# A change to a kernel

A Trainium2 kernel in raw Bass for eight cores. Each change is traced through the code before it is run; then its result is given, and at the end why.

## The inputs

From the reference program:

~~~python
kernel_name = 'mk_xattn_ffn_d2_seqx_r8_2c94a7'
~~~

The reference program's inputs, by name, type and shape, before any split over the cores:

~~~text
x: float32 [32, 128, 128]
ctx_1024: float32 [32, 128, 128]
L0_xattn_Wq: float32 [128, 128]
L0_xattn_bq: float32 [128]
L0_xattn_Wk: float32 [128, 128]
L0_xattn_bk: float32 [128]
L0_xattn_Wv: float32 [128, 128]
L0_xattn_bv: float32 [128]
L0_xattn_Wo: float32 [128, 128]
L0_xattn_bo: float32 [128]
L0_ffn_clip_x: float32 [1]
L0_ffn_clip_down: float32 [1]
L0_ffn_w_gate: float32 [352, 128]
L0_ffn_w_up: float32 [352, 128]
L0_ffn_w_down: float32 [128, 352]
L1_xattn_Wq: float32 [128, 128]
L1_xattn_Wk: float32 [128, 128]
L1_xattn_Wv: float32 [128, 128]
L1_xattn_bv: float32 [128]
L1_xattn_Wo: float32 [128, 128]
L1_xattn_bo: float32 [128]
L1_ffn_gate_w: float32 [16, 128]
L1_ffn_expert_bias: float32 [16]
L1_ffn_w1: float32 [16, 128, 128]
L1_ffn_w2: float32 [16, 128, 128]
L1_ffn_w3: float32 [16, 128, 128]
L1_ffn_sw1: float32 [128, 128]
L1_ffn_sw2: float32 [128, 128]
L1_ffn_sw3: float32 [128, 128]
~~~

## The kernel

This version passes the check below. Parts that the changes do not touch are left out, as marked.

~~~python
from contextlib import ExitStack, contextmanager
import concourse.bass as bass
from concourse import mybir
F32 = mybir.dt.float32
F16 = mybir.dt.float16
BF16 = mybir.dt.bfloat16
ALU = mybir.AluOpType
ACT = mybir.ActivationFunctionType
AX = mybir.AxisListType
P = 128
B = 32
S = 128
D = 128
H = 16
DK = D // H
HG = 4
NG = H // HG
CB = 4
CT = CB * S
# ... lines 20 to 22 left out
OB = B // CORES
NT = B * S
INNER = 352
ROWS = [128, 128, 96]
NI = len(ROWS)
E = 16
TOPK = 4
R = HG * DK
MROW = 3 * R
VW = DK + 1
SCALE = float(DK) ** -0.5
MSCALE = 1024.0
EPS = 1e-5
QMAX = 127.0
# ... lines 37 to 43 stand in the diff
    deepest = max(lag for lag, _ in stages)
    for n in range(count + deepest):
        for lag, stage in stages:
            if 0 <= n - lag < count:
                stage(n - lag, (n - lag) % 2)
def build(nc, x, ctxT, w, consts, outT):
    ds = bass.ds
    with ExitStack() as top:
        def sb(name, shape, dt=F32):
            return top.enter_context(nc.sbuf_tensor(name, shape, dt))
        def sem(name):
            return top.enter_context(nc.semaphore(name))
        X = sb("X", [P, B, D])
# ... lines 57 to 65 left out
        identf = packed[:, 0:P]
# ... lines 67 to 75 left out
        onesf = sb("onesf", [P, P])
        bor = sb("bor", [1, 2, D])
        BVW = sb("BVW", [P, 2, D])
        BO = sb("BO", [P, 2, D])
        HL = sb("HL", [P, 2, 4, CT], F16)
        KD = sb("KD", [P, 2, HG, CT], F16)
        QDW = sb("QDW", [P, 2, NG * HG * CT // 2])
        QD = [QDW[:, u, :].bitcast(F16).rearrange("p (g h t) -> p g h t", g=NG, h=HG) for u in range(2)]
        KPB = sb("KPB", [P, 2, NG, CT], F16)
        KP = [KPB[:, u] for u in range(2)]
        VR = sb("VR", [P, 3, CB, H, VW])
        HOWN = sb("HOWN", [P, NI, CT])
# ... lines 88 to 97 stand in the diff
            nc.vector.tensor_copy(MEAN[:, :], moments[:, b:b + CB, 0])
            nc.vector.tensor_scalar(VAR[:, :], moments[:, b:b + CB, 1], EPS, None, ALU.add).then_inc(step, 1)
            dve.wait_ge(step, 2)
            nc.vector.tensor_tensor(NWS[:, :], RSTD[:, :], RSTD[:, :], ALU.mult).then_inc(step, 1)
            dve.wait_ge(step, 3)
            nc.vector.tensor_tensor(NWS[:, :], NWS[:, :], VAR[:, :], ALU.mult).then_inc(step, 1)
            dve.wait_ge(step, 4)
            nc.vector.tensor_scalar(NWS[:, :], NWS[:, :], -0.5, 1.5, ALU.mult, ALU.add).then_inc(step, 1)
            dve.wait_ge(step, 5)
            nc.vector.tensor_tensor(RSTD[:, :], NWS[:, :], RSTD[:, :], ALU.mult).then_inc(step, 1)
# ... lines 108 to 114 left out
        def k_stores(scratch, u):
            rows = scratch.rearrange("(m n d) t -> m d n t", n=3, d=DK)
            return [(rows[:, :, n, :], HL[:, u, part, :]) for n, part in ((0, k_hi), (2, k_hi), (1, k_lo))]
        def q_stores(scratch, u):
            rows = scratch.rearrange("(m n d) t -> m d n t", n=3, d=DK)
            return [(rows[:, :, n, :], HL[:, u, part, :]) for n, part in ((0, q_hi), (1, q_hi), (2, q_lo))]
# ... lines 121 to 126 left out
        K_PIECE, V_PIECE, XT_PIECE, Q_PIECE = range(4)
# ... lines 128 to 130 left out
        def layer(L):
# ... lines 132 to 136 left out
            if first:
                PIECES = [(4 * c + p - (5 if c else 9), c, p) for c in range(chunks) for p in range(4)]
                PIECES += [(4 * chunks + p - 5, chunks, p) for p in (K_PIECE, V_PIECE)]
            else:
                PIECES = [(-2, 0, XT_PIECE), (-1, 0, Q_PIECE)]
            order = {(c, p): n for n, (_, c, p) in enumerate(PIECES)}
# ... lines 143 to 164 left out
            with ExitStack() as own:
                def osb(name, shape, dt=F32):
                    return own.enter_context(nc.sbuf_tensor(f"{name}{L}", shape, dt))
# ... lines 168 to 176 left out
                if first:
# ... lines 178 to 183 left out
                    spread, last_root = sem("k_spread"), sem("last_root")
# ... lines 185 to 187 left out
                piece_mm, kept, low = (sem(f"{n}_{t}") for n in ("piece_mm", "piece_kept", "low_made"))
                stored_q = [sem(f"q_stored{u}_{t}") for u in range(2)]
                prob_in = [sem(f"probs_operands_loaded{u}_{t}") for u in range(2)]
                s_mm, maxed = sem(f"scores_ready_{t}"), sem(f"maxima_taken_{t}")
                m_turned, m_kept = sem(f"maxima_turned_{t}"), sem(f"maxima_kept_{t}")
                m_in = [sem(f"maxima_row_loaded{u}_{t}") for u in range(2)]
# ... lines 194 to 208 left out
                with nc.Block() as block:
                    @block.sync
                    def _(sp):
                        def load_ctx(c):
                            if c >= 2:
                                sp.wait_ge(piece_mm, order[c - 2, V_PIECE] + 1)
                            col = c % NC
                            sp.dma_start(CX[:, c % 2, :], ctxT[:, col * CT:(col + 1) * CT]).then_inc(cx_in[c % 2], 16)
                        def store(c, piece, stores, done):
                            sp.wait_ge(kept, order[c, piece] + 1)
                            for n, (dst, src) in enumerate(stores):
                                if n == len(stores) - 1:
                                    sp.wait_ge(low, low_order[c, piece] + 1)
                                sp.dma_start(dst, src).then_inc(done, 16)
# ... lines 223 to 226 left out
                        def load_k(c):
                            u = q_slot(c)
                            sp.wait_ge(stored_k[u], 48 * (c // 2 + 1))
                            if c < 2:
                                sp.wait_ge(rows_set[c], 1)
                            else:
                                sp.wait_ge(st_mm, ((c - 1) * CB) * NG)
                            for dst, src in k_loads(k_scratch[u], u):
                                sp.dma_start(dst, src).then_inc(prob_in[u], 16)
                        def load_q(c):
                            u = q_slot(c)
                            sp.wait_ge(stored_q[u], 48 * (c // 2 + 1))
                            if first and c < 2:
                                sp.wait_ge(zeroed[c], 1)
                            elif first:
                                sp.wait_ge(st_mm, ((c - 1) * CB) * NG)
                            for dst, src in q_loads(q_scratch[u], u):
                                sp.dma_start(dst, src).then_inc(prob_in[u], 16)
                        def store_maxima(b):
                            u, tok = q_slot(b // CB), slice(b % CB * S, (b % CB + 1) * S)
                            sp.wait_ge(m_kept, b + 1)
# ... lines 248 to 255 left out
                        for s in range(START, LAST):
# ... lines 257 to 273 left out
                            if first and 0 <= s - 8 < len(ffn_loads):
                                dst, src = ffn_loads[s - 8]
                                sp.dma_start(dst, src).then_inc(ffn_in, 16)
                        if first:
                            load_k(chunks)
                            u = q_slot(chunks)
                            sp.wait_ge(prob_in[u], 16 * (NPROB * (chunks // 2) + 1))
                    @block.gpsimd
                    def _(pool):
                        count = [0]
                        def link(ins):
                            count[0] += 1
                            ins.then_inc(pstep, 1)
                            pool.wait_ge(pstep, count[0])
                        def normalise(which, moments, aggregated, c, out, done):
                            b = slice(c * CB, (c + 1) * CB)
                            full = [P, CB, D]
# ... lines 291 to 301 left out
                            nc.gpsimd.tensor_tensor(out, out, r.unsqueeze(2).to_broadcast(full), ALU.mult).then_inc(done, 1)
                        def normalise_in(c):
                            if c >= 2:
                                pool.wait_ge(piece_mm, order[c - 2, XT_PIECE] + 1)
# ... lines 306 to 309 left out
                        def add_bias(c):
# ... lines 311 to 314 left out
                            nc.gpsimd.tensor_tensor(xs, xs, BO[:, L, :].unsqueeze(1).to_broadcast([P, CB, D]),
                                                    ALU.add).then_inc(biased, 1)
                        def split_weights(n):
# ... lines 318 to 322 left out
                            nc.gpsimd.tensor_tensor(lo, w_raw[:, :], hi, ALU.subtract).then_inc(w_split, 1)
                        def load_weights(n):
# ... lines 325 to 328 left out
                            pool.dma_start(raw[:, 0:E, :], w[a]).then_inc(w_in, 16)
                            pool.dma_start(raw[:, E, :], w[b]).then_inc(w_in, 16)
                        if first:
                            prepare_pool(pool, root)
                            for s in range(START, LAST + 3):
                                if s == -3:
                                    nc.gpsimd.memset(QDW[:, 1, :], 0.0).then_inc(zeroed[1], 1)
# ... lines 336 to 352 left out
                    def _(pe):
                        def piece(c, p):
# ... lines 355 to 357 left out
                            if not first or n >= 4 and (c, p) != (1, V_PIECE):
                                wait(pe, kept, n)
                                wait(pe, low, sum(order[cp] < n for cp in LOWS))
                            if first and (c, p) == (1, V_PIECE):
                                pe.wait_ge(kept, order[0, XT_PIECE] + 1)
# ... lines 363 to 374 left out
                            if p == Q_PIECE:
                                pe.wait_ge(kept, order[c, XT_PIECE] + 1)
# ... lines 377 to 511 left out
                    def _(act):
                        def keep_piece(c, p):
# ... lines 514 to 519 left out
                            if p in (K_PIECE, Q_PIECE):
                                part, bias = (k_hi, 1) if p == K_PIECE else (q_hi, 0)
# ... lines 522 to 539 left out
                        def probs(b, g):
                            act.wait_ge(st_mm, b * NG + g + 1)
                            wait(act, pv, b * NG + g - 3)
                            nc.scalar.activation(PT[:, g, :], bank[2 + g % 2], ACT.Exp, scale=SCALE).then_inc(exped, 1)
                        def keep_maxima(b):
                            act.wait_ge(m_turned, b + 1)
                            wait(act, m_in[b % 2], 16 * (b // 2))
                            nc.scalar.mul(MT[:, b % 2, :], bank[6][0:H, 0:S], -1.0 / MSCALE).then_inc(m_kept, 1)
                        def keep_out_T(b):
                            act.wait_ge(pv, b * NG + NG)
                            wait(act, turned, b - 1)
                            nc.scalar.copy(OT[:, b % 2, :], bank[4]).then_inc(ot_kept, 1)
                        def keep_out_F(b):
                            act.wait_ge(of_turned, b + 1)
                            wait(act, proj, b - 1)
                            nc.scalar.copy(OF[:, b % 2, :], bank[7][:, 0:S]).then_inc(of_kept, 1)
# ... lines 556 to 562 left out
                        for s in range(START, LAST):
# ... lines 564 to 580 left out
                            if first and s == 2:
                                act.wait_ge(biases_mm, 1)
                                nc.scalar.copy(BO[:, :, :], bank[7][:, 0:2 * D]).then_inc(biases_made, 1)
                                act.wait_ge(clips_in, 16 * len(clip_loads))
                                nc.scalar.activation(SIG[:, :], clips[:, :], ACT.Exp, scale=-1.0).then_inc(expd, 1)
# ... lines 586 to 592 left out
                    def _(dve):
                        def stats_in(b):
                            if b % CB == 0:
                                dve.wait_ge(x_in[b // CB], 16)
                            nc.vector.bn_stats(STATS[:, 0, b, :], X[:, b, :]).then_inc(st0, 1)
# ... lines 598 to 600 left out
                        def make_low(c, p):
                            weights = 1 if not first or c == chunks else 0
                            u = q_slot(c)
                            part, bias = (k_hi, 1) if p == K_PIECE else (q_hi, 0)
                            dve.wait_ge(kept, order[c, p] + 1)
                            nc.vector.scalar_tensor_tensor(HL[:, u, part + 1, :], piece_bank(c, p), bqk[:, weights, bias:bias + 1],
                                                           HL[:, u, part, :], ALU.add, ALU.subtract).then_inc(low, 1)
                        def spread_k(c):
                            u = q_slot(c)
                            dve.wait_ge(kept, order[c, K_PIECE] + 1)
# ... lines 611 to 615 left out
                            ins.then_inc(spread, 1)
                        def normalise(b):
# ... lines 618 to 620 left out
                            nc.vector.reciprocal(REC[:, b % 2, :].unsqueeze(2), out[:, :, DK:DK + 1]).then_inc(recd, 1)
                            dve.wait_ge(recd, b + 1)
                            nc.vector.tensor_tensor(OQ[:, b % 2, :].rearrange("p (h d) -> p h d", d=DK), out[:, :, 0:DK],
                                                    REC[:, b % 2, :].unsqueeze(2).to_broadcast([P, H, DK]),
                                                    ALU.mult).then_inc(normed, 1)
                        def maxima(b, half):
# ... lines 627 to 630 left out
                            nc.vector.tensor_reduce(M[:, b % 2, 2 * HG * half:2 * HG * (half + 1)],
                                                    PS[:, at:at + 1024].rearrange("p (h t) -> p h t", t=S),
                                                    AX.X, ALU.max).then_inc(maxed, 1)
                        def residual(b):
# ... lines 635 to 637 left out
                            nc.vector.tensor_tensor(X[:, b, :], bank[7][:, S:S + D], X[:, b, :], ALU.add).then_inc(added, 1)
                        def stats_out(b):
                            dve.wait_ge(added, b + 1)
                            nc.vector.bn_stats(STATS[:, 1, b, :], X[:, b, :]).then_inc(st1, 1)
# ... lines 642 to 748 left out
        def prepare_vector(dve):
# ... lines 750 to 752 left out
            nc.vector.memset(onesf[:, :], 1.0).then_inc(const_made, 1)
# ... lines 754 to 777 left out
        def ffn_weights_vector(dve):
            count = [0]
            def link(ins):
                count[0] += 1
                ins.then_inc(chain, 1)
            def linked():
                dve.wait_ge(chain, count[0])
            def largest():
                dve.wait_ge(ffn_in, 16 * len(ffn_loads))
                dve.wait_ge(padded, 1)
                link(nc.vector.tensor_reduce(SW[:, 0:2 * NI], WR[:, :, :], AX.X, ALU.max, apply_absolute_value=True))
            def largest_down():
                link(nc.vector.tensor_reduce(SW[:, 2 * NI:], WDR[:, :], AX.X, ALU.max, apply_absolute_value=True))
            def scales():
                linked()
                link(nc.vector.tensor_scalar(SW[:, :], SW[:, :], 1.0 / QMAX, None, ALU.mult))
            def inverses():
                linked()
                link(nc.vector.reciprocal(ISW[:, :], SW[:, :]))
            def round_tiles(k):
                def stage():
                    linked()
                    for m in range(k * NI, (k + 1) * NI):
                        rows = WR[0:ROWS[m % NI], m, :]
                        ins = nc.vector.tensor_scalar(rows, rows, ISW[0:ROWS[m % NI], m:m + 1], MAGIC, ALU.mult, ALU.add)
                    link(ins)
                return stage
            def round_down():
                link(nc.vector.tensor_scalar(WDR[:, :], WDR[:, :], ISW[:, 2 * NI:], MAGIC, ALU.mult, ALU.add))
            def clip_tiles():
                linked()
                nc.vector.tensor_scalar(WR[:, :, :], WR[:, :, :], MAGIC, QMAX, ALU.subtract, ALU.min).then_inc(quantised, 1)
            def clip_down():
# ... lines 811 to 826 stand in the diff
            def sigmoid():
# ... lines 828 to 834 stand in the diff
                for i, rows in enumerate(ROWS):
                    nc.tensor.transpose(bank[k][:, P * i:P * i + rows], WR[0:rows, NI * k + i, :], identf[0:rows, 0:rows])
            for i, rows in enumerate(ROWS):
                out = bank[i][:, INNER:INNER + D] if i < NI - 1 else bank[5][0:rows, 0:D]
                nc.tensor.transpose(out, WDR[:, P * i:P * i + rows], identf)
            pe.wait_ge(sd_made, 1)
            nc.tensor.matmul(bank[5][:, D:2 * D], onesf[:, :], sd_diag[:, :], start=True, stop=True).then_inc(w_turned, 1)
        def ffn_weights_act(act):
            act.wait_ge(w_turned, 1)
            for k in range(2):
                nc.scalar.copy(WGT[:, k, :], bank[k][:, 0:INNER])
                nc.scalar.copy(WDT[:, k, :], bank[k][:, INNER:INNER + D])
            nc.scalar.copy(WDT[0:ROWS[-1], NI - 1, :], bank[5][0:ROWS[-1], 0:D])
            nc.scalar.copy(SDB[:, :], bank[5][:, D:2 * D])
        def ffn():
            LAST_TILE = NI - 1
            TURN, MUL = 1, 2
            RING = 4
            up_bank = bank[2:2 + RING]
            with ExitStack() as own:
                def osb(name, shape, dt=F32):
                    return own.enter_context(nc.sbuf_tensor(name, shape, dt))
                QX = osb("QX", [P, 2, CB, D])
                XQ = osb("XQ", [P, 2, CT], BF16)
                SL = osb("SL", [P, RING, CT])
# ... lines 860 to 871 left out
                gate_mm, up_mm, silu = sem("gate_mm"), sem("up_mm"), sem("silu_done")
                hid, hid_last, up_kept = sem("hidden_made"), sem("hidden_last_made"), sem("up_last_kept")
                maxed = sem("hidden_maxed")
                h_rounded, h_clipped, h_ints = sem("h_rounded"), sem("h_clipped"), sem("h_integers")
                h_last, down, step = sem("h_last_integers"), sem("down_mm"), sem("ffn_step")
                def hidden_of(n):
                    return HOWN[:, :, :] if n < OWN else HS[:, n % 2]
                def product_done(eng, m):
                    if m >= 0:
# ... lines 881 to 883 left out
                        else:
                            eng.wait_ge(hid, n * LAST_TILE + i + 1)
# ... lines 886 to 895 left out
                with nc.Block() as block:
                    @block.vector
                    def _(dve):
                        count = [0]
                        def link(ins):
                            count[0] += 1
                            ins.then_inc(step, 1)
                            dve.wait_ge(step, count[0])
# ... lines 904 to 911 left out
                        def product(n, i):
                            m = n * NI + i
                            dve.wait_ge(up_mm, m + 1)
                            dve.wait_ge(silu, m + 1)
                            nc.vector.tensor_tensor(hidden_of(n)[:, i, :], up_bank[m % RING], SL[:, m % RING, :],
                                                    ALU.mult).then_inc(hid, 1)
                        def maxima(n):
                            dve.wait_ge(hid, (n + 1) * LAST_TILE)
# ... lines 920 to 926 left out
                        nc.vector.tensor_reduce(AMX[:, 0, 0:1], CMX[:, :], AX.X, ALU.max).then_inc(x_max, 1)
# ... lines 928 to 931 left out
                        nc.vector.tensor_scalar(SWX[:, :], SW[:, 0:2 * NI], SACT[:, 0:1], None, ALU.mult).then_inc(x_scale, 1)
# ... lines 933 to 945 left out
                        nc.vector.tensor_reduce(AMX[:, 1, 0:1], CMS[:, :], AX.X, ALU.max).then_inc(h_max, 1)
# ... lines 947 to 955 left out
                        nc.vector.tensor_scalar(HQ[0:rows, LAST_TILE, :], last, MAGIC, None, ALU.subtract).then_inc(h_last, 1)
# ... lines 957 to 960 left out
                        dve.wait_ge(down, 1)
# ... lines 962 to 973 left out
                    def _(pool):
                        def clip(n):
                            if n:
                                pool.wait_ge(rounded, n + 1)
                                nc.gpsimd.tensor_scalar(QX[:, n % 2], QX[:, n % 2], MAGIC + QMAX, MAGIC - QMAX - 1.0,
                                                        ALU.min, ALU.max).then_inc(quant, 1)
                        def product(n):
                            m = n * NI + LAST_TILE
                            pool.wait_ge(up_kept, n + 1)
                            if n >= OWN + 2:
                                pool.wait_ge(maxed, n - 1)
                            rows = ROWS[LAST_TILE]
                            nc.gpsimd.tensor_tensor(hidden_of(n)[0:rows, LAST_TILE, :], UL[0:rows, n % 2, :],
                                                    SL[0:rows, m % RING, :], ALU.mult).then_inc(hid_last, 1)
                        chunks_staged([(0, clip), (MUL, product)])
                    @block.tensor
                    def _(pe):
                        def whole_amax(which, part, whole):
                            pe.wait_ge(part, 1)
                            nc.tensor.transpose(amax_bank[0:1, 0:P], AMX[:, which, 0:1], identf).then_inc(amax_row, 1)
# ... lines 994 to 1006 left out
                        def gate_up(*which):
                            def stage(n):
                                for i in which:
                                    m, rows = n * NI + i, ROWS[i]
                                    if i == 0:
                                        pe.wait_ge(xq, n + 1)
                                    if m >= 2:
                                        pe.wait_ge(silu, m - 1)
                                    nc.tensor.matmul(bank[m % 2][0:rows, :], WGT[:, 0, P * i:P * i + rows], XQ[:, n % 2, :],
                                                     start=True, stop=True).then_inc(gate_mm, 1)
                                    up_read(pe, m - RING)
                                    nc.tensor.matmul(up_bank[m % RING][0:rows, :], WGT[:, 1, P * i:P * i + rows],
                                                     XQ[:, n % 2, :], start=True, stop=True).then_inc(up_mm, 1)
                            return stage
# ... lines 1021 to 1025 left out
                        pe.wait_ge(silu, NC * NI)
# ... lines 1027 to 1036 left out
                        ins.then_inc(down, 1)
                        warm(WARM_DOWN)
                    @block.scalar
                    def _(act):
                        def round_input(n):
                            if n >= 2:
                                act.wait_ge(turned, n - 1)
                            xn = XOWN[:, :, :] if n < OWN else X[:, n * CB:(n + 1) * CB, :]
                            nc.scalar.activation(QX[:, n % 2], xn, ACT.Copy, bias=MAGIC, scale=INV[:, 0:1]).then_inc(rounded, 1)
                        def integers(n):
                            act.wait_ge(turned, n + 1)
                            if n >= 2:
                                act.wait_ge(up_mm, (n - 1) * NI)
                            nc.scalar.activation(XQ[:, n % 2, :], bank[6 + n % 2], ACT.Copy, bias=-MAGIC).then_inc(xq, 1)
                        def gate_silu(*which):
                            def stage(n):
                                for i in which:
                                    m, rows = n * NI + i, ROWS[i]
                                    act.wait_ge(gate_mm, m + 1)
                                    product_done(act, m - RING)
                                    nc.scalar.activation(SL[0:rows, m % RING, :], bank[m % 2][0:rows, :], ACT.Silu,
                                                         scale=SWX[0:rows, i:i + 1]).then_inc(silu, 1)
                                    if i == LAST_TILE:
                                        act.wait_ge(up_mm, m + 1)
                                        product_done(act, m - 2 * NI)
                                        nc.scalar.copy(UL[0:rows, n % 2, :], up_bank[m % RING][0:rows, :]).then_inc(up_kept, 1)
                            return stage
                        nc.scalar.activation(RS[:, 0:1], onesf[:, 0:1], ACT.Silu)
                        act.wait_ge(x_scale, 1)
                        chunks_staged([(0, round_input), (MUL, gate_silu(0, 1)), (TURN, integers), (MUL, gate_silu(2))])
                        act.wait_ge(h_scale, 1)
                        for i in range(LAST_TILE):
                            nc.scalar.activation(HOWN[:, i, :], HOWN[:, i, :], ACT.Copy, bias=MAGIC,
                                                 scale=RS[:, i:i + 1]).then_inc(h_rounded, 1)
                        for i in range(LAST_TILE):
                            act.wait_ge(h_clipped, i + 1)
                            nc.scalar.activation(HQ[:, i, :], HOWN[:, i, :], ACT.Copy, bias=-MAGIC).then_inc(h_ints, 1)
        W1, W3, W2 = ([part[:, n * n_w:(n + 1) * n_w].rearrange("p (e i) -> p e i", i=D) for part in (w_hi, w_lo)]
                      for n in range(3))
        def moe():
            TOK = OB * S
# ... lines 1078 to 1085 stand in the diff
                def osb(name, shape, dt=F32):
                    return own.enter_context(nc.sbuf_tensor(name, shape, dt))
                XN = osb("XNR", [P, OB, D])
                XT = osb("XTR", [P, TOK])
                XH, XL = osb("XHR", [P, TOK], F16), osb("XLR", [P, TOK], F16)
                T8 = osb("T8", [P, OB, 8])
# ... lines 1092 to 1115 stand in the diff
                    else:
                        eng.wait_ge(hid_lo_last, j + 1 - POOL_LOWS)
# ... lines 1118 to 1123 stand in the diff
                            nc.tensor.matmul(out, weights[0][:, e, :], hi, start=first, stop=False, skip_group_check=True)
                            nc.tensor.matmul(out, weights[0][:, e, :], lo, start=False, stop=False, skip_group_check=True)
# ... lines 1126 to 1181 stand in the diff
                            down_mm(j)
                    @block.scalar
# ... lines 1184 to 1210 stand in the diff
                            make_hi(j)
                        act.wait_ge(down, EN)
                        nc.scalar.copy(YT[:, :], ybank[:, :]).then_inc(yk, 1)
                        act.wait_ge(yk, 1)
                        act.dma_start(outT, YT[:, :]).then_inc(stored, 16)
                        act.wait_ge(stored, 16)
                    @block.gpsimd
                    def _(pool):
                        own_power(pool, root)
                        for j in range(POOL_LOWS):
                            pool.wait_ge(hid_hi, j + 1)
                            if j >= SLOTS:
                                pool.wait_ge(down, j - SLOTS + 1)
                            make_low(nc.gpsimd, j).then_inc(hid_lo, 1)
                    @block.vector
                    def _(dve):
                        count = [0]
                        def link(ins):
                            count[0] += 1
                            ins.then_inc(chain, 1)
                            dve.wait_ge(chain, count[0])
                        def make_product(j):
                            dve.wait_ge(up_mm, j + 1)
# ... lines 1234 to 1240 stand in the diff
                            if j >= SLOTS:
                                low_made(dve, j - SLOTS)
# ... lines 1243 to 1251 stand in the diff
                        for b in range(OB):
                            nc.vector.tensor_scalar(XN[:, b, :], X[:, b, :], MEAN[:, b:b + 1], RSTD[:, b:b + 1],
                                                    ALU.subtract, ALU.mult).then_inc(xn, 1)
# ... lines 1255 to 1263 stand in the diff
                        link(nc.vector.memset(T8[:, :, TOPK:], -BIG))
                        for b in range(OB):
                            ins = nc.vector.match_replace(CUT[:, b, :], T8[:, b, :], BI[:, b, :], BIG)
                        link(ins)
                        link(nc.vector.tensor_tensor(ABOVE[:, :, :], CUT[:, :, 0:E], BI[:, :, 0:E], ALU.is_equal))
                        link(nc.vector.scalar_tensor_tensor(SC[:, :, :], ABOVE[:, :, :], -BIG, RAW[:, :, :],
                                                            ALU.mult, ALU.add))
                        link(nc.vector.tensor_reduce(CNT[:, :], SC[:, :, :], AX.X, ALU.max))
                        nc.vector.tensor_tensor(SC[:, :, :], SC[:, :, :], CNT[:, :].unsqueeze(2).to_broadcast(full),
                                                ALU.subtract).then_inc(ex, 1)
                        make_product(0)
# ... lines 1275 to 1288 stand in the diff
                                make_product(j + AHEAD)
                        for j in range(POOL_LOWS, EN):
                            dve.wait_ge(hid_hi, j + 1)
                            dve.wait_ge(down, j - SLOTS + 1)
# ... lines 1293 to 1298 stand in the diff
        moe()
def kernel(**inputs):
    import ml_dtypes
    import numpy as np
    import concourse.bacc as bacc
    from concourse.bass_utils import run_bass_kernel_spmd
    a = {k: np.asarray(v) for k, v in inputs.items()}
    i = np.arange(S)
    hidden = i[:, None] <= i[None, :]
# ... lines 1308 to 1315 left out
    shared = {
# ... lines 1317 to 1319 left out
        "clip_x": a["L0_ffn_clip_x"], "clip_down": a["L0_ffn_clip_down"],
# ... lines 1321 to 1328 left out
    for core in range(CORES):
# ... lines 1330 to 1343 left out
~~~

## The check

Each version is built for the chip and then run in the instruction-level simulator with its race detector on. The run must end, and the outputs must be finite and agree with the reference within bounds. A version can fail by a data race, a semaphore race, a deadlock, NaN or inf, wrong values, a read of memory that it has not written, or a refusal by the build. The simulator fills memory that was never written with NaN and refuses most reads of bytes that still belong to an earlier tile. The race detector takes semaphore waits and drains, with what follows from them, as order. Queue order serves between TensorE's matmuls and transposes, except in the row-tile case below; on another engine it does not order a compute instruction's write after an earlier compute instruction's read, whatever the distance. It also counts as data races, when nothing orders them, two engines on one PSUM bank and 32-partition quadrant, reads included; two matmuls from different row tiles of one tiling mode into one bank and quadrant; and two Pool instructions in which different Q7 cores both read or both write the same 16 partitions, the cores being counted from each operand's start partition. A wait on an engine's compute instruction covers its earlier compute instructions. Most reads of SBUF or PSUM bytes last written under another tensor's name are refused, padding included.

## Change 1, to the kernel above

~~~diff
--- before.py
+++ after.py
@@ -37,7 +37,6 @@
 PACKED = P + 8 * D + 6 + HG
 MAGIC = 12582912.0
 BIG = 1e30
-LOSCALE = 2048.0
 def span(n, size):
     return slice(n * size, (n + 1) * size) if isinstance(n, int) else bass.ds(n * size, size)
 def pipeline(stages, count):
@@ -88,10 +87,8 @@
         EXPERTS = E + 1
         n_w = EXPERTS * D
         w_hi, w_lo = (sb(f"experts_{part}", [P, 3 * n_w], F16) for part in ("hi", "lo"))
-        SEL = sb("SEL", [2 * E, E, P], F16)
         GW = sb("GW", [P, E])
         EB = sb("EB", [P, E])
-        sel_col = sb("sel_col", [2 * E, E])
         PS = top.enter_context(nc.psum_tensor("PS", [P, 8 * 512], F32))
         bank = [PS[:, n * 512:(n + 1) * 512] for n in range(8)]
         def chunk_root(dve, moments, b, step):
@@ -811,16 +808,6 @@
                 nc.vector.tensor_scalar(WDR[:, :], WDR[:, :], MAGIC, QMAX, ALU.subtract, ALU.min).then_inc(quantised, 1)
             def diagonal():
                 nc.vector.tensor_scalar(sd_diag[:, :], identf, SW[:, 2 * NI:], None, ALU.mult).then_inc(sd_made, 1)
-            def select_columns():
-                link(nc.vector.scalar_tensor_tensor(sel_col[:, :], identf[0:2 * E, E:2 * E], 1.0 / LOSCALE,
-                                                    identf[0:2 * E, 0:E], ALU.mult, ALU.add))
-            def select(part):
-                def stage():
-                    if part == 0:
-                        linked()
-                    e = slice(part * E // 2, (part + 1) * E // 2)
-                    nc.vector.tensor_copy(SEL[:, e, :], sel_col[:, e].unsqueeze(2).to_broadcast([2 * E, E // 2, P]))
-                return stage
             def sigmoid_sum():
                 dve.wait_ge(expd, 1)
                 link(nc.vector.tensor_scalar(SIG[:, :], SIG[:, :], 1.0, None, ALU.add))
@@ -828,7 +815,7 @@
                 linked()
                 link(nc.vector.reciprocal(SIG[:, :], SIG[:, :]))
             return [largest, largest_down, scales, inverses, round_tiles(0), round_tiles(1), round_down, clip_tiles,
-                    clip_down, diagonal, select_columns, select(0), select(1), sigmoid_sum, sigmoid]
+                    clip_down, diagonal, sigmoid_sum, sigmoid]
         def ffn_weights_tensor(pe):
             pe.wait_ge(quantised, 2)
             for k in range(2):
@@ -1078,8 +1065,11 @@
             EN = E + 1
             SHARED = E
             order = [SHARED] + list(range(E))
-            AHEAD = 3
+            AHEAD = 8
             RING = AHEAD + 2
+            BEFORE_GATES = 5
+            GATE_LOADS = ((0, 1), (1, 4), (4, 8), (8, 12), (12, 16))
+            BANKS = 3
             SLOTS = 4
             POOL_LOWS = EN - 2
             with ExitStack() as own:
@@ -1092,24 +1082,27 @@
                 RAW, ABOVE, EQ, SC = (osb(n, [P, OB, E]) for n in ("RAW", "ABOVE", "EQ", "SC"))
                 BI, CUT = osb("BI", [P, OB, E + TOPK]), osb("CUT", [P, OB, E + TOPK])
                 CNT = osb("CNT", [P, OB])
-                GH = osb("GH", [P, OB, E], F16)
-                GP = osb("GP", [P, OB, 2 * E])
-                GT = osb("GT", [2 * E, TOK], F16)
-                SL = osb("SLE", [P, 2, TOK])
+                GT = osb("GT", [E, TOK])
+                GB = QDW[:, :, :].rearrange("p u (e t) -> p (u e) t", t=TOK)
+                SL = osb("SLE", [P, BANKS, TOK])
                 HU = osb("HU", [P, RING, TOK])
                 HE = osb("HE", [P, SLOTS, TOK])
                 HH, HL = (osb(n, [P, SLOTS, TOK], F16) for n in ("HH", "HLE"))
                 YT = osb("YT", [P, TOK])
                 xn, turned, x_kept, x_hi, x_lo = (sem(f"m_{n}") for n in ("normed", "turned", "xt_kept", "x_hi", "x_lo"))
                 logits, chain, ex = sem("m_logits"), sem("router_chain"), sem("router_exp")
+                logits_kept = sem("m_logits_kept")
                 gates, g_turned, g_kept = sem("gates"), sem("gates_turned"), sem("gates_kept")
-                gate_mm, up_mm, spread, down = sem("e_gate_mm"), sem("e_up_mm"), sem("gates_spread"), sem("e_down_mm")
+                gate_mm, up_mm, down = sem("e_gate_mm"), sem("e_up_mm"), sem("e_down_mm")
+                gates_out = sem("gates_stored")
+                gates_in = [sem(f"gates_loaded{n}") for n in range(len(GATE_LOADS))]
                 silu, product, hid = sem("e_silu"), sem("e_product"), sem("e_hidden")
                 hid_hi, hid_lo, hid_lo_last = sem("e_hidden_hi"), sem("e_hidden_lo"), sem("e_hidden_lo_last")
                 yk, stored = sem("y_kept"), sem("out_stored")
                 root = sem("own_root_moe")
                 full = [P, OB, E]
-                ybank, gbanks, rbank = bank[4], (bank[5], bank[6]), bank[7]
+                gate_bank, up_bank = (bank[0], bank[1], bank[5]), (bank[2], bank[3], bank[6])
+                ybank, rbank = bank[4], bank[7]
                 def low_made(eng, j):
                     if j < POOL_LOWS:
                         eng.wait_ge(hid_lo, j + 1)
@@ -1118,6 +1111,13 @@
                 def make_low(engine, j):
                     return engine.tensor_tensor(HL[:, j % SLOTS, :], HE[:, j % SLOTS, :], HH[:, j % SLOTS, :], ALU.subtract)
                 with nc.Block() as block:
+                    @block.sync
+                    def _(sp):
+                        sp.wait_ge(g_kept, 1)
+                        sp.dma_start(gate_scratch, GT[:, :]).then_inc(gates_out, 16)
+                        sp.wait_ge(gates_out, 16)
+                        for n, (a, b) in enumerate(GATE_LOADS):
+                            sp.dma_start(GB[:, a:b, :], gate_scratch[a:b].partition_broadcast(P)).then_inc(gates_in[n], 16)
                     @block.tensor
                     def _(pe):
                         def split_product(out, weights, e, hi, lo, first, last):
@@ -1126,56 +1126,44 @@
                             return nc.tensor.matmul(out, weights[1][:, e, :], hi, start=False, stop=last,
                                                     skip_group_check=True)
                         def gate_up(j):
-                            k, e = j % 2, order[j]
-                            if j >= 2:
-                                pe.wait_ge(silu, j - 1)
-                            split_product(bank[k][:, :], W1, e, XH[:, :], XL[:, :], True, True).then_inc(gate_mm, 1)
-                            if j >= 2:
-                                pe.wait_ge(product, j - 1)
-                            split_product(bank[2 + k][:, :], W3, e, XH[:, :], XL[:, :], True, True).then_inc(up_mm, 1)
-                        def spread_gates(j):
-                            e = order[j]
-                            if e == SHARED:
-                                return
-                            if j == 1:
-                                pe.wait_ge(g_kept, 1)
-                            if j >= 3:
-                                pe.wait_ge(hid, j - 1)
-                            nc.tensor.matmul(gbanks[j % 2][:, :], SEL[:, e, :], GT[:, :],
-                                             start=True, stop=True).then_inc(spread, 1)
+                            k, e = j % BANKS, order[j]
+                            if j >= BANKS:
+                                pe.wait_ge(silu, j - BANKS + 1)
+                            split_product(gate_bank[k], W1, e, XH[:, :], XL[:, :], True, True).then_inc(gate_mm, 1)
+                            if j >= BANKS:
+                                pe.wait_ge(product, j - BANKS + 1)
+                            split_product(up_bank[k], W3, e, XH[:, :], XL[:, :], True, True).then_inc(up_mm, 1)
                         def down_mm(j):
                             k = j % SLOTS
                             low_made(pe, j)
-                            ins = split_product(ybank[:, :], W2, order[j], HH[:, k, :], HL[:, k, :], j == 0, j == EN - 1)
-                            ins.then_inc(down, 1)
-                            if j == 0:
-                                for b in range(OB):
-                                    nc.tensor.matmul(ybank[:, b * S:(b + 1) * S], X[:, b, :], identf, start=False,
-                                                     stop=False, skip_group_check=True)
+                            split_product(ybank, W2, order[j], HH[:, k, :], HL[:, k, :], False, j == EN - 1).then_inc(down, 1)
                         warm(WARM_MOE)
+                        for b in range(OB):
+                            nc.tensor.matmul(ybank[:, b * S:(b + 1) * S], X[:, b, :], identf, start=True,
+                                             stop=False, skip_group_check=True)
                         for b in range(OB):
                             pe.wait_ge(xn, b + 1)
                             ins = nc.tensor.transpose(rbank[:, b * S:(b + 1) * S], XN[:, b, :], identf)
                         ins.then_inc(turned, 1)
+                        pe.wait_ge(x_lo, 1)
+                        gate_up(0)
                         pe.wait_ge(x_kept, 1)
                         for b in range(OB):
-                            ins = nc.tensor.matmul(gbanks[0][:, b * E:(b + 1) * E], XT[:, b * S:(b + 1) * S], GW[:, :],
+                            ins = nc.tensor.matmul(gate_bank[1][:, b * E:(b + 1) * E], XT[:, b * S:(b + 1) * S], GW[:, :],
                                                    start=True, stop=True)
                         ins.then_inc(logits, 1)
-                        pe.wait_ge(x_lo, 1)
-                        for j in range(AHEAD):
+                        pe.wait_ge(logits_kept, 2)
+                        for j in range(1, BEFORE_GATES):
                             gate_up(j)
                         pe.wait_ge(gates, 1)
                         for b in range(OB):
-                            ins = nc.tensor.transpose(rbank[0:2 * E, b * S:(b + 1) * S], GP[:, b, :], identf)
+                            ins = nc.tensor.transpose(rbank[0:E, b * S:(b + 1) * S], EQ[:, b, :], identf)
                         ins.then_inc(g_turned, 1)
+                        for j in range(BEFORE_GATES, AHEAD):
+                            gate_up(j)
                         for j in range(EN):
                             if j + AHEAD < EN:
                                 gate_up(j + AHEAD)
-                            if j < EN - 1:
-                                spread_gates(j)
-                            if j == EN - 2:
-                                spread_gates(EN - 1)
                             if j >= 2:
                                 down_mm(j - 2)
                         for j in (EN - 2, EN - 1):
@@ -1184,27 +1172,28 @@
                     def _(act):
                         def make_silu(j):
                             act.wait_ge(gate_mm, j + 1)
-                            if j >= 2:
-                                act.wait_ge(product, j - 1)
-                            nc.scalar.activation(SL[:, j % 2, :], bank[j % 2][:, :], ACT.Silu).then_inc(silu, 1)
+                            if j >= BANKS:
+                                act.wait_ge(product, j - BANKS + 1)
+                            nc.scalar.activation(SL[:, j % BANKS, :], gate_bank[j % BANKS], ACT.Silu).then_inc(silu, 1)
                         def make_hi(j):
                             act.wait_ge(hid, j + 1)
                             if j >= SLOTS:
                                 act.wait_ge(down, j - SLOTS + 1)
                             nc.scalar.copy(HH[:, j % SLOTS, :], HE[:, j % SLOTS, :]).then_inc(hid_hi, 1)
+                        nc.scalar.activation(YT[:, 0:1], onesf[:, 0:1], ACT.Silu)
                         act.wait_ge(turned, 1)
+                        nc.scalar.copy(XH[:, :], rbank[:, :]).then_inc(x_hi, 1)
                         nc.scalar.copy(XT[:, :], rbank[:, :]).then_inc(x_kept, 1)
-                        act.wait_ge(x_kept, 1)
-                        nc.scalar.copy(XH[:, :], rbank[:, :]).then_inc(x_hi, 1)
-                        nc.scalar.activation(YT[:, 0:1], XT[:, 0:1], ACT.Silu)
                         make_silu(0)
-                        nc.scalar.activation(YT[:, 1:2], XT[:, 0:1], ACT.Exp)
+                        nc.scalar.activation(YT[:, 1:2], onesf[:, 0:1], ACT.Exp)
                         act.wait_ge(ex, 1)
                         nc.scalar.activation(EQ[:, :, :], SC[:, :, :], ACT.Exp).then_inc(ex, 1)
-                        make_silu(1)
-                        make_silu(2)
+                        for j in range(1, BEFORE_GATES):
+                            make_silu(j)
                         act.wait_ge(g_turned, 1)
-                        nc.scalar.copy(GT[:, :], rbank[0:2 * E, :]).then_inc(g_kept, 1)
+                        nc.scalar.copy(GT[:, :], rbank[0:E, :]).then_inc(g_kept, 1)
+                        for j in range(BEFORE_GATES, AHEAD):
+                            make_silu(j)
                         for j in range(EN):
                             if j + AHEAD < EN:
                                 make_silu(j + AHEAD)
@@ -1234,7 +1223,7 @@
                             dve.wait_ge(silu, j + 1)
                             if j >= RING:
                                 dve.wait_ge(hid, j - RING + 1)
-                            nc.vector.tensor_tensor(HU[:, j % RING, :], bank[2 + j % 2][:, :], SL[:, j % 2, :],
+                            nc.vector.tensor_tensor(HU[:, j % RING, :], up_bank[j % BANKS], SL[:, j % BANKS, :],
                                                     ALU.mult).then_inc(product, 1)
                         def gate(j):
                             dve.wait_ge(product, j + 1)
@@ -1243,9 +1232,10 @@
                             if order[j] == SHARED:
                                 ins = nc.vector.tensor_copy(HE[:, j % SLOTS, :], HU[:, j % RING, :])
                             else:
-                                dve.wait_ge(spread, j)
+                                e = order[j]
+                                dve.wait_ge(gates_in[sum(b <= e for _, b in GATE_LOADS)], 16)
                                 ins = nc.vector.tensor_tensor(HE[:, j % SLOTS, :], HU[:, j % RING, :],
-                                                              gbanks[j % 2][:, :], ALU.mult)
+                                                              GB[:, e, :], ALU.mult)
                             ins.then_inc(hid, 1)
                         nc.vector.memset(BI[:, :, E:], -BIG)
                         chunk_root(dve, MV1, 0, root)
@@ -1255,9 +1245,10 @@
                         dve.wait_ge(x_hi, 1)
                         nc.vector.tensor_tensor(XL[:, :], rbank[:, :], XH[:, :], ALU.subtract).then_inc(x_lo, 1)
                         dve.wait_ge(logits, 1)
-                        nc.vector.tensor_copy(RAW[:, :, :], gbanks[0][:, 0:OB * E])
-                        link(nc.vector.tensor_tensor(BI[:, :, 0:E], gbanks[0][:, 0:OB * E].rearrange("p (b e) -> p b e", b=OB),
-                                                     EB[:, :].unsqueeze(1).to_broadcast(full), ALU.add))
+                        nc.vector.tensor_copy(RAW[:, :, :], gate_bank[1][:, 0:OB * E]).then_inc(logits_kept, 1)
+                        nc.vector.tensor_tensor(BI[:, :, 0:E], gate_bank[1][:, 0:OB * E].rearrange("p (b e) -> p b e", b=OB),
+                                                EB[:, :].unsqueeze(1).to_broadcast(full), ALU.add).then_inc(logits_kept, 1)
+                        dve.wait_ge(logits_kept, 2)
                         for b in range(OB):
                             ins = nc.vector.max(T8[:, b, :], BI[:, b, 0:E])
                         link(ins)
@@ -1275,14 +1266,10 @@
                         dve.wait_ge(ex, 2)
                         link(nc.vector.tensor_reduce(CNT[:, :], EQ[:, :, :], AX.X, ALU.add))
                         link(nc.vector.reciprocal(CNT[:, :], CNT[:, :]))
-                        link(nc.vector.tensor_tensor(EQ[:, :, :], EQ[:, :, :], CNT[:, :].unsqueeze(2).to_broadcast(full),
-                                                     ALU.mult))
-                        link(nc.vector.tensor_copy(GH[:, :, :], EQ[:, :, :]))
-                        nc.vector.tensor_copy(GP[:, :, 0:E], GH[:, :, :])
-                        link(nc.vector.tensor_tensor(GP[:, :, E:], EQ[:, :, :], GH[:, :, :], ALU.subtract))
-                        nc.vector.tensor_scalar(GP[:, :, E:], GP[:, :, E:], LOSCALE, None, ALU.mult).then_inc(gates, 1)
-                        make_product(1)
-                        make_product(2)
+                        nc.vector.tensor_tensor(EQ[:, :, :], EQ[:, :, :], CNT[:, :].unsqueeze(2).to_broadcast(full),
+                                                ALU.mult).then_inc(gates, 1)
+                        for j in range(1, AHEAD):
+                            make_product(j)
                         for j in range(EN):
                             gate(j)
                             if j + AHEAD < EN:
@@ -1293,6 +1280,7 @@
                             make_low(nc.vector, j).then_inc(hid_lo_last, 1)
         k_scratch, q_scratch = ([nc.dram_tensor(f"{n}_scratch{u}", [3 * D, CT], F16, kind="Internal").ap()
                                  for u in range(2)] for n in "kq")
+        gate_scratch = nc.dram_tensor("gate_scratch", [E, OB * S], F32, kind="Internal").ap()
         layer(0)
         ffn()
         layer(1)
~~~

### Trace

1. The hunks in order.
 - Constants: `LOSCALE` goes.
 - Top-level tensors `SEL` and `sel_col` go.
 - `select_columns` and `select` leave the FFN weight stages and their list.
 - `moe`: `AHEAD` 3 to 8, so `RING` is 10; new `BEFORE_GATES`, `GATE_LOADS`, `BANKS`.
 - Buffers: `GH` and `GP` go; `GT` becomes [16, 512] F32; `GB` is a view of `QDW`; `SL` has 3 slots. Semaphores `logits_kept`, `gates_out`, `gates_in` are new and `spread` goes. Gate banks become 0, 1, 5 and up banks 2, 3, 6.
 - A new sync program stores `GT` to `gate_scratch` and loads it back broadcast.
 - TensorE: three-bank `gate_up`; the residual matmuls into `ybank` move to the front with `start=True`; logits go to bank 1; the transpose reads `EQ`.
 - ScalarE: `XH` is now copied before `XT`, and the wait on `x_kept` between them goes.
 - VectorE: bank and slot indices, `gates_in` waits, `logits_kept`, the shorter gate chain.
 - DRAM tensor `gate_scratch` is added.

2. Removed selection stages. `select(0)` held a `linked()`, and `sigmoid` holds its own. `sigmoid_sum` waits on `expd`. `count` in that function follows the `link` calls actually made, so no constant goes stale. No printed line still reads `SEL`, `sel_col`, `GP` or `GH`. Closed.

3. The `GB` view. `QDW` holds NG*HG*CT//2 = 4*4*512/2 = 4096 F32 per u. With `TOK` = 4*128 = 512, e is 8 and (u e) is 16, so `GB` is [128, 16, 512]. The loads write it under the name `QDW` before any read, so no foreign-name read arises. Its earlier users sit in layer Blocks that precede the `moe` Block. `gate_scratch` is assigned before `moe()` is called, so the closure finds it.

4. Gate path. Which semaphore covers expert e? `sum(b <= e for _, b in GATE_LOADS)` gives 0 for e=0, 1 for e=1..3, 2 for 4..7, 3 for 8..11, 4 for 12..15, matching the ranges. The store waits `g_kept`, and the loads wait `gates_out` at 16, the full count the Trainium skill asks for in its DMA page. Each load has its own semaphore. A broadcast source may repeat. `GT` rows 0..15 come from `rbank[0:E, :]`, a PSUM read by ScalarE. Closed.

5. Deadlock question. PE: `gate_up(0)`, logits, `logits_kept` 2, then j=1..4.
 - j=3 needs silu 1 and product 1: `make_silu(0)` comes before ACT's `ex` wait, and `make_product(0)` follows DVE's `ex` increment.
 - j=4 needs silu 2 and product 2: `make_silu(1)` follows the `EQ` exponential, and `make_product(1)` follows `gates`, neither of which needs PE beyond the logits.
 - PE then waits `gates`, transposes, and raises `g_turned`; ACT has by then only needed `gate_mm` up to 5.
 - j=7 needs silu 5 and product 5, both issued without a wait on the gates.
 - In the loop `gate_up(8)` needs product 6; DVE makes products 1..7 before `gate(0)`.
 - `make_product(10)` needs hid 1, given by `gate(0)`. The last, j=16, needs hid 7 and is issued after `gate(8)`.
 No cycle.

6. Bank reuse. Bank 1 holds the logits, read by two VectorE instructions that both raise `logits_kept`; PE waits for 2 before `gate_up(1)`. Banks 0, 1, 5 recur every three j: `gate_up(j)` waits silu j-2, which is the read of j-3. Up banks likewise wait product j-2. `SL` slot j%3 is guarded in `make_silu` by product j-2. Closed.

7. The reordered `rbank` copies. ACT now reads:
 `nc.scalar.copy(XH[:, :], rbank[:, :]).then_inc(x_hi, 1)`
 `nc.scalar.copy(XT[:, :], rbank[:, :]).then_inc(x_kept, 1)`
 VectorE does `dve.wait_ge(x_hi, 1)` and then `nc.vector.tensor_tensor(XL[:, :], rbank[:, :], XH[:, :], ALU.subtract)`. Is the second ACT copy ordered against that read? In the earlier order `x_hi` was raised by the last ACT read of `rbank`, so it covered the `XT` copy too. Now `x_hi` is raised by the first one. A wait on it covers ACT's instructions up to the `XH` copy only. The `XT` copy comes after, and ACT waits for nothing of VectorE between the two. VectorE waits for no `x_kept`; the only reader of that semaphore is PE. Both instructions read all 128 partitions of bank 7.

8. Does read against read count? The check counts two engines on one PSUM bank and quadrant, reads included. The Trainium skill's PSUM page says the same of the chip: ScalarE-read with VectorE-read on one bank and quadrant raises `PSUM_COLLISION` and mostly returns wrong data. Both engines become ready at the same increment, so the overlap is the natural schedule. No indirect order exists either: `x_lo` leads on only to `gate_up(0)`, and `x_kept` leads to the logits, after both reads. This is an unordered pair, a PSUM bank conflict.

9. The residual in `ybank`. Four matmuls write columns b*128..b*128+127 of bank 4, each with `start=True`. The Trainium skill's PSUM page says `first_mm` clears the written-bits of the whole 2 KiB bank in the quadrants written, data kept. After b=3 only columns 384..511 have the bit set. The first `split_product(ybank, W2, ..., False, ...)` runs with `start=False` over 512 columns: 0..383 find clear bits and are overwritten, so X for b=0,1,2 is lost; only b=3 accumulates. The old code opened the bank once with the expert product and added X with `start=False`. Output rows of three of four batches would therefore miss the residual: finite wrong values, seen only at the output comparison.

10. Remaining places. The `EQ` transpose takes [128, 16] into `rbank[0:16]`; it follows `gates`, which follows ACT's exponential and with it the `XT` copy, so that `rbank` rewrite is ordered. The silu table warm-ups write `YT[:, 0:1]` and `YT[:, 1:2]` from `onesf`, written in the preparation, and `YT` is rewritten at the end after `down` reaches EN, which depends on later ACT work. The space total cannot be formed: `moe` gains about 13 KiB of its own and loses under 1 KiB, with 4 KiB of top-level `SEL` freed.

11. Weighing. Two faults hold on every schedule. The `XT` copy against the `XL` subtraction on bank 7 is unordered and occurs near the start of the Block; the detector meets it during the run. The cleared written-bits in bank 4 show only when outputs are compared after the run. The forecast is a data race, a PSUM bank conflict between ScalarE and VectorE on `rbank`, with wrong values behind it.

Verdict before the run: it fails with a data race (chance of passing: 3 in 100).

### Result

The version failed with a data race.

~~~text
PsumBankConflict: PSUM bank conflict (core 0): DVE READ(PS) and the earlier Activation READ(PS) both use PSUM bank 7, partitions 0-31, and nothing orders them: the earlier instruction is Activation instruction #358 and engine DVE is only synchronized with Activation instructions through #357.
Prior Instruction I-5354 : ACT TensorCopy out=[dt.float32@XTR_set:[[512, 128], [1, 512]]] in=[dt.float32@PS_set+3584:[[4096, 128], [1, 512]]]  update:S[m_xt_kept]++1
Current Instruction I-5524 : DVE TensorTensor wait:S[m_x_hi]>=1 out=[dt.float16@XLR_set:[[512, 128], [1, 512]]] in=[dt.float32@PS_set+3584:[[4096, 128], [1, 512]], dt.float16@XHR_set:[[512, 128], [1, 512]]] op=AluOpType.subtract  update:S[m_x_lo]++1
~~~

## Trying a fix

Steps 7 and 8 found this: Activation #358 is the `XT` copy, and `x_hi` synchronizes DVE only through #357, the `XH` copy. The repair here orders `XT` after `XL`, keeping `XH` first. Step 9's `start=True` in `ybank` needs mending too.

~~~diff
--- before.py
+++ after.py
@@ -1140,5 +1140,5 @@
                         warm(WARM_MOE)
                         for b in range(OB):
-                            nc.tensor.matmul(ybank[:, b * S:(b + 1) * S], X[:, b, :], identf, start=True,
+                            nc.tensor.matmul(ybank[:, b * S:(b + 1) * S], X[:, b, :], identf, start=b == 0,
                                              stop=False, skip_group_check=True)
                         for b in range(OB):
@@ -1184,4 +1184,5 @@
                         act.wait_ge(turned, 1)
                         nc.scalar.copy(XH[:, :], rbank[:, :]).then_inc(x_hi, 1)
+                        act.wait_ge(x_lo, 1)
                         nc.scalar.copy(XT[:, :], rbank[:, :]).then_inc(x_kept, 1)
                         make_silu(0)
~~~

ScalarE now reads bank 7 for `XT` only after the `XL` subtraction, which needs just `x_hi`, so no cycle arises. In bank 4 only b=0 clears the written-bits; b=1 to 3 overwrite clear columns and set them, so all 512 columns hold X when the experts accumulate. Later bank and slot waits count out. The remaining risk is a fault in the left-out parts or in the rounding of the gates path. Chance of passing: 88 in 100.

The patched version passed the check.

The pass confirms that the two reads of bank 7 are now ordered. The patch cures the fault and keeps `XH` first; it gives up only the overlap of the `XT` copy with the subtraction, which the bank forbids. `dve.wait_ge(x_kept, 1)` in place of the `x_hi` wait was another place. The `start=b == 0` hunk was not run alone, so the pass does not prove step 9, and the patched version was not run on a chip.

## Why change 1 failed

The rule, from the check's text, is that two engines on one PSUM bank and quadrant conflict when nothing orders them, reads included. Before the change `XT` was copied first and `x_hi` was raised by the later ScalarE copy, so one VectorE wait covered both.

The trace in hindsight. The forecast was right, by the right cause; step 7 decided it.

Step 8 has one false phrase, "Both engines become ready at the same increment". The subtraction waits on `x_hi`, while the `XT` copy waits on no increment after `turned` and merely follows the `XH` copy on ScalarE's queue. The conclusion stands. Step 10 also calls both table warm-ups silu ones: the write to `YT[:, 1:2]` is an `ACT.Exp` activation, which changes nothing in the argument there.

The second fault, step 9, is not in the patched version: `start=b == 0` clears the bank's bits once, so columns 0 to 383 keep X as well as 384 to 511. The wrong values it predicted were never seen, because the conflict stopped the only run that had the old line. The pass leaves no failure from the gate path, the wait order or the space that step 10 could not total.

To carry over. When a change swaps two reads of one PSUM bank on an engine, check which of them raises the semaphore that another engine waits on before it reads that bank: a wait covers nothing issued after the raising instruction.
